# The overflow guard of a two-level attention kernel: exp scale per level, denominator check and rerun flag

A Trainium2 kernel in raw Bass, reviewed for correctness before it was run.

## The reference

~~~python
import numpy as np
import jax
import jax.numpy as jnp
def _softmax(x, axis=-1):
    return jax.nn.softmax(x, axis=axis)
def _gelu(x):
    return jax.nn.gelu(x, approximate=True)
def _silu(x):
    return jax.nn.silu(x)
def _sigmoid(x):
    return jax.nn.sigmoid(x)
def _layernorm(x, axis=-1, eps=1e-05):
    m = jnp.mean(x, axis=axis, keepdims=True)
    v = jnp.var(x, axis=axis, keepdims=True)
    return (x - m) / jnp.sqrt(v + eps)
def _scatter_add(tgt, idx, src, axis=0):
    return tgt.at[idx].add(src)
def _segment_sum(src, seg, n):
    return jax.ops.segment_sum(src, seg, n)
kernel_name = 'mk_prb_d1_jaxref_r4_a33c2a'
def setup_inputs(seed: int=0):
    np.random.seed(seed)
    _w = jnp.asarray
    def _L0_attn_setup():
        import jax, jax.numpy as jnp
        import numpy as np
        from jax import lax
        B, S, D = (8, 256, 256)
        DH = D // 2
        H = 8
        DK = DH // H
        DFF = 4 * D
        ALPHA, BETA = (0.1, 0.1)
        EPS = 1e-05
        PARAM_SPECS = [('wq1', (DH, DH)), ('bq1', (DH,)), ('wk1', (DH, DH)), ('bk1', (DH,)), ('wv1', (DH, DH)), ('bv1', (DH,)), ('wo1', (DH, DH)), ('bo1', (DH,)), ('wq2', (DH, DH)), ('bq2', (DH,)), ('wk2', (DH, DH)), ('bk2', (DH,)), ('wv2', (DH, DH)), ('bv2', (DH,)), ('wo2', (DH, DH)), ('bo2', (DH,)), ('g1', (DH,)), ('be1', (DH,)), ('g2', (DH,)), ('be2', (DH,)), ('w_ff1', (DFF, D)), ('b_ff1', (DFF,)), ('w_ff2', (D, DFF)), ('b_ff2', (D,)), ('g_ff', (D,)), ('be_ff', (D,))]
        def layernorm(x, g, b):
            m = jnp.mean(x, axis=-1, keepdims=True)
            v = jnp.mean(jnp.square(x - m), axis=-1, keepdims=True)
            return (x - m) * lax.rsqrt(v + EPS) * g + b
        def mha(xin, wq, bq, wk, bk, wv, bv, wo, bo):
            b, s, _ = xin.shape
            q = (xin @ wq.T + bq).reshape(b, s, H, DK)
            k = (xin @ wk.T + bk).reshape(b, s, H, DK)
            v = (xin @ wv.T + bv).reshape(b, s, H, DK)
            scores = jnp.einsum('bshd,bthd->bhst', q, k) * (1.0 / np.sqrt(DK).astype(np.float32))
            a = jax.nn.softmax(scores, axis=-1)
            o = jnp.einsum('bhst,bthd->bshd', a, v).reshape(b, s, DH)
            return o @ wo.T + bo
        def holt(x, alpha, beta):
            x0 = x[:, 0]
            def step(carry, xt):
                level, trend = carry
                nl = alpha * xt + (1.0 - alpha) * (level + trend)
                nt = beta * (nl - level) + (1.0 - beta) * trend
                return ((nl, nt), nl)
            _, lv = lax.scan(step, (x0, jnp.zeros_like(x0)), jnp.swapaxes(x[:, 1:], 0, 1))
            return jnp.concatenate([x0[:, None], jnp.swapaxes(lv, 0, 1)], axis=1)
        key = jax.random.key(seed)
        inp = {'x': jax.random.normal(jax.random.fold_in(key, 0), (B, S, D), jnp.float32)}
        for i, (name, shape) in enumerate(PARAM_SPECS):
            k = jax.random.fold_in(key, i + 1)
            if name.startswith('g'):
                inp[name] = jnp.ones(shape, jnp.float32)
            elif name.startswith('b'):
                inp[name] = jnp.zeros(shape, jnp.float32)
            else:
                inp[name] = jax.random.normal(k, shape, jnp.float32) * 0.02
        return inp
    _L0_attn_in = _L0_attn_setup()
    def _L0_ffn_setup():
        import jax, jax.numpy as jnp
        import numpy as np
        HIDDEN = 256
        INTER = 1024
        key = jax.random.key(seed)
        k1, k2, k3, k4, k5 = jax.random.split(key, 5)
        hidden_states = jax.random.normal(k1, (4, 512, HIDDEN), dtype=jnp.float32)
        W1 = jax.random.normal(k2, (HIDDEN, INTER), dtype=jnp.float32) * (1.0 / np.sqrt(HIDDEN))
        b1 = jax.random.normal(k3, (INTER,), dtype=jnp.float32) * 0.02
        W2 = jax.random.normal(k4, (INTER, HIDDEN), dtype=jnp.float32) * (1.0 / np.sqrt(INTER))
        b2 = jax.random.normal(k5, (HIDDEN,), dtype=jnp.float32) * 0.02
        return {'hidden_states': hidden_states, 'W1': W1, 'b1': b1, 'W2': W2, 'b2': b2}
    _L0_ffn_in = _L0_ffn_setup()
    _d = {'L0_attn_x': _L0_attn_in['x'], 'L0_attn_wq1': _L0_attn_in['wq1'], 'L0_attn_bq1': _L0_attn_in['bq1'], 'L0_attn_wk1': _L0_attn_in['wk1'], 'L0_attn_bk1': _L0_attn_in['bk1'], 'L0_attn_wv1': _L0_attn_in['wv1'], 'L0_attn_bv1': _L0_attn_in['bv1'], 'L0_attn_wo1': _L0_attn_in['wo1'], 'L0_attn_bo1': _L0_attn_in['bo1'], 'L0_attn_wq2': _L0_attn_in['wq2'], 'L0_attn_bq2': _L0_attn_in['bq2'], 'L0_attn_wk2': _L0_attn_in['wk2'], 'L0_attn_bk2': _L0_attn_in['bk2'], 'L0_attn_wv2': _L0_attn_in['wv2'], 'L0_attn_bv2': _L0_attn_in['bv2'], 'L0_attn_wo2': _L0_attn_in['wo2'], 'L0_attn_bo2': _L0_attn_in['bo2'], 'L0_attn_g1': _L0_attn_in['g1'], 'L0_attn_be1': _L0_attn_in['be1'], 'L0_attn_g2': _L0_attn_in['g2'], 'L0_attn_be2': _L0_attn_in['be2'], 'L0_attn_w_ff1': _L0_attn_in['w_ff1'], 'L0_attn_b_ff1': _L0_attn_in['b_ff1'], 'L0_attn_w_ff2': _L0_attn_in['w_ff2'], 'L0_attn_b_ff2': _L0_attn_in['b_ff2'], 'L0_attn_g_ff': _L0_attn_in['g_ff'], 'L0_attn_be_ff': _L0_attn_in['be_ff'], 'L0_ffn_W1': _L0_ffn_in['W1'], 'L0_ffn_b1': _L0_ffn_in['b1'], 'L0_ffn_W2': _L0_ffn_in['W2'], 'L0_ffn_b2': _L0_ffn_in['b2']}
    _x0 = _d['L0_attn_x']
    _d['L0_attn_x'] = jax.random.normal(jax.random.fold_in(jax.random.key(seed), 1), (4, 2048, 256), dtype=_x0.dtype)
    del _x0
    return _d
def reference(L0_attn_x, L0_attn_wq1, L0_attn_bq1, L0_attn_wk1, L0_attn_bk1, L0_attn_wv1, L0_attn_bv1, L0_attn_wo1, L0_attn_bo1, L0_attn_wq2, L0_attn_bq2, L0_attn_wk2, L0_attn_bk2, L0_attn_wv2, L0_attn_bv2, L0_attn_wo2, L0_attn_bo2, L0_attn_g1, L0_attn_be1, L0_attn_g2, L0_attn_be2, L0_attn_w_ff1, L0_attn_b_ff1, L0_attn_w_ff2, L0_attn_b_ff2, L0_attn_g_ff, L0_attn_be_ff, L0_ffn_W1, L0_ffn_b1, L0_ffn_W2, L0_ffn_b2):
    def _L0_attn_ref(x, wq1, bq1, wk1, bk1, wv1, bv1, wo1, bo1, wq2, bq2, wk2, bk2, wv2, bv2, wo2, bo2, g1, be1, g2, be2, w_ff1, b_ff1, w_ff2, b_ff2, g_ff, be_ff):
        import jax, jax.numpy as jnp
        import numpy as np
        from jax import lax
        B, S, D = (8, 256, 256)
        DH = D // 2
        H = 8
        DK = DH // H
        DFF = 4 * D
        ALPHA, BETA = (0.1, 0.1)
        EPS = 1e-05
        PARAM_SPECS = [('wq1', (DH, DH)), ('bq1', (DH,)), ('wk1', (DH, DH)), ('bk1', (DH,)), ('wv1', (DH, DH)), ('bv1', (DH,)), ('wo1', (DH, DH)), ('bo1', (DH,)), ('wq2', (DH, DH)), ('bq2', (DH,)), ('wk2', (DH, DH)), ('bk2', (DH,)), ('wv2', (DH, DH)), ('bv2', (DH,)), ('wo2', (DH, DH)), ('bo2', (DH,)), ('g1', (DH,)), ('be1', (DH,)), ('g2', (DH,)), ('be2', (DH,)), ('w_ff1', (DFF, D)), ('b_ff1', (DFF,)), ('w_ff2', (D, DFF)), ('b_ff2', (D,)), ('g_ff', (D,)), ('be_ff', (D,))]
        def layernorm(x, g, b):
            m = jnp.mean(x, axis=-1, keepdims=True)
            v = jnp.mean(jnp.square(x - m), axis=-1, keepdims=True)
            return (x - m) * lax.rsqrt(v + EPS) * g + b
        def mha(xin, wq, bq, wk, bk, wv, bv, wo, bo):
            b, s, _ = xin.shape
            q = (xin @ wq.T + bq).reshape(b, s, H, DK)
            k = (xin @ wk.T + bk).reshape(b, s, H, DK)
            v = (xin @ wv.T + bv).reshape(b, s, H, DK)
            scores = jnp.einsum('bshd,bthd->bhst', q, k) * (1.0 / np.sqrt(DK).astype(np.float32))
            a = jax.nn.softmax(scores, axis=-1)
            o = jnp.einsum('bhst,bthd->bshd', a, v).reshape(b, s, DH)
            return o @ wo.T + bo
        def holt(x, alpha, beta):
            x0 = x[:, 0]
            def step(carry, xt):
                level, trend = carry
                nl = alpha * xt + (1.0 - alpha) * (level + trend)
                nt = beta * (nl - level) + (1.0 - beta) * trend
                return ((nl, nt), nl)
            _, lv = lax.scan(step, (x0, jnp.zeros_like(x0)), jnp.swapaxes(x[:, 1:], 0, 1))
            return jnp.concatenate([x0[:, None], jnp.swapaxes(lv, 0, 1)], axis=1)
        xh = x[:, :, :DH]
        x1 = layernorm(xh + mha(xh, wq1, bq1, wk1, bk1, wv1, bv1, wo1, bo1), g1, be1)
        xs = holt(x, ALPHA, BETA)
        xsh = xs[:, :, :DH]
        x2 = layernorm(xsh + mha(xsh, wq2, bq2, wk2, bk2, wv2, bv2, wo2, bo2), g2, be2)
        y = jnp.concatenate([x1, x2], axis=-1)
        y_ff = jax.nn.relu(y @ w_ff1.T + b_ff1) @ w_ff2.T + b_ff2
        return layernorm(y + y_ff, g_ff, be_ff)
    def _L0_ffn_ref(hidden_states, W1, b1, W2, b2):
        import jax, jax.numpy as jnp
        import numpy as np
        HIDDEN = 256
        INTER = 1024
        h = jax.nn.relu(jnp.einsum('bsh,hi->bsi', hidden_states, W1) + b1)
        return jnp.einsum('bsi,ih->bsh', h, W2) + b2
    x = L0_attn_x
    xn = _layernorm(x, axis=-1)
    x = x + _L0_attn_ref(xn, L0_attn_wq1, L0_attn_bq1, L0_attn_wk1, L0_attn_bk1, L0_attn_wv1, L0_attn_bv1, L0_attn_wo1, L0_attn_bo1, L0_attn_wq2, L0_attn_bq2, L0_attn_wk2, L0_attn_bk2, L0_attn_wv2, L0_attn_bv2, L0_attn_wo2, L0_attn_bo2, L0_attn_g1, L0_attn_be1, L0_attn_g2, L0_attn_be2, L0_attn_w_ff1, L0_attn_b_ff1, L0_attn_w_ff2, L0_attn_b_ff2, L0_attn_g_ff, L0_attn_be_ff) + _L0_ffn_ref(xn, L0_ffn_W1, L0_ffn_b1, L0_ffn_W2, L0_ffn_b2)
    return x
_drawn_inputs = setup_inputs
def setup_inputs(seed=0):
    import zlib
    import numpy as np
    out = dict(_drawn_inputs(seed))
    spreads = {'L0_attn_bq1': (0.0, 0.8),
     'L0_attn_bk1': (0.0, 2.0),
     'L0_attn_bv1': (0.0, 0.8),
     'L0_attn_bo1': (0.0, 0.307),
     'L0_attn_bq2': (0.0, 2.0),
     'L0_attn_bk2': (0.0, 2.0),
     'L0_attn_bv2': (0.0, 0.319),
     'L0_attn_bo2': (0.0, 0.1),
     'L0_attn_g1': (1.0, 0.2),
     'L0_attn_be1': (0.0, 0.1),
     'L0_attn_g2': (1.0, 0.2),
     'L0_attn_be2': (0.0, 0.1),
     'L0_attn_b_ff1': (0.0, 0.336),
     'L0_attn_b_ff2': (0.0, 0.1),
     'L0_attn_g_ff': (1.0, 0.2),
     'L0_attn_be_ff': (0.0, 0.1)}
    factors = {'L0_attn_wq1': 8.0,
     'L0_attn_wk1': 8.0,
     'L0_attn_wv1': 8.0,
     'L0_attn_wo1': 6.206,
     'L0_attn_wq2': 29.226,
     'L0_attn_wk2': 24.689,
     'L0_attn_wv2': 8.0,
     'L0_ffn_b1': 7.667,
     'L0_ffn_b2': 5.504}
    for name, (base, spread) in spreads.items():
        noise = np.random.default_rng([zlib.crc32(name.encode()), seed]).standard_normal(out[name].shape)
        drawn = base * np.exp(spread * noise) if base else spread * noise
        out[name] = jnp.asarray(drawn.astype(out[name].dtype))
    for name, factor in factors.items():
        out[name] = (out[name] * factor).astype(out[name].dtype)
    return out
~~~

## The kernel before

This version passed the check below.

Parts that the change does not touch are left out, as marked.

~~~python
import numpy as np
import concourse.bass as bass
from concourse import mybir
from contextlib import ExitStack, contextmanager
from types import SimpleNamespace
B, S, D = 4, 2048, 256
DH = D // 2
HEADS, DK = 8, 16
FF = 1024
EPS = 1e-5
ALPHA, BETA = 0.1, 0.1
P = 128
TILES = S // P
CHUNK = 512
CHUNKS = S // CHUNK
CT = CHUNK // P
GROUPS = 2
GH = HEADS // GROUPS
ROW = P // GH
HB = FF // P
SLOT = 1024
SUM_LIMIT = 1e30
K_PART = [0, 1, 0, 2, 0, 1]
Q_PART = [0, 0, 1, 0, 2, 1]
STACK = DK * len(K_PART)
ROWS = STACK + 2
_WIDTHS = [("wqk", 4 * P), ("bqk", 4), ("wv", 2 * HEADS * ROW), ("bv", 2 * HEADS * ROW), ("wo", 2 * GROUPS * P),
           ("bo", 2 * DH), ("gamma", D), ("beta", D), ("gamma_ff", D), ("beta_ff", D), ("b_ff2", D), ("b2", D),
           ("b_ff1", HB), ("b1", HB), ("ident", P), ("holt", CHUNK), ("holt_state", 2 * CT), ("carry", CHUNK),
           ("carry_state", 2), ("own", HEADS)]
COLS, _at = {}, 0
for _name, _w in _WIDTHS:
    COLS[_name] = (_at, _at + _w)
    _at += _w
N_COLS = _at
SAMPLE = 32
MAX_USES = {"sample": TILES * HEADS * SAMPLE // SLOT, "all": HEADS * TILES * 2}
UNITS = GROUPS * CHUNKS
STEPS = 2 * TILES
LOADS = len(K_PART) * 2 + 2
class Steps:
    def __init__(self, eng, sem):
        self.eng, self.sem, self.base, self.n = eng, sem, 0, 0
    def __call__(self, instruction):
        self.n += 1
        return instruction.then_inc(self.sem, 1)
    def settle(self, wait=None):
        (wait or self.eng.wait_ge)(*(() if wait is None else (self.eng,)), self.sem, self.base + self.n)
    @contextmanager
    def over(self, times, per):
        base, n = self.base, self.n
        with self.eng.Fori(0, times) as i:
            self.base = base + i * per
            yield i
            assert self.n == n + per, (self.n - n, per)
        self.base, self.n = base, n + times * per
class Order:
    def __init__(self, mode):
        self.n = 0
        self.turn = self.take(4)
        self.branch = []
        for a in range(2):
            k = self.take(2)
            state = self.take(1) if a == 0 else None
            holt = self.take(2) if a == 0 else None
            self.branch.append(dict(k=k, state=state, holt=holt, v=self.take(4), q=self.take(2),
                                    max=self.take(MAX_USES[mode]), turn=self.take(1)))
        self.resid = self.take(2)
        self.out = [self.take(2), self.take(2)]
        self.uses = self.n
    def take(self, k):
        self.n += k
        return self.n - k
def build(nc, x, packed, w_ff, w_ffn, out, modes=("sample", "all")):
    f32, bf16, i32 = mybir.dt.float32, mybir.dt.bfloat16, mybir.dt.int32
    ALU, ACT, AX = mybir.AluOpType, mybir.ActivationFunctionType, mybir.AxisListType
    ds = bass.ds
    ctx = ExitStack()
    with ctx:
        def sb(name, shape, dt=f32):
            return ctx.enter_context(nc.sbuf_tensor(name, shape, dt))
        def dram(name, shape, dt):
            return nc.dram_tensor(name, shape, dt, kind="Internal").ap()
        con = sb("con", [P, N_COLS])
        xn = sb("xn", [P, TILES, D])
        resid = sb("resid", [P, TILES, D])
        xt = sb("xt", [P, 2, S])
        xt_hi = sb("xt_hi", [P, S])
        att = xt
        v_sb = sb("v_sb", [P, 2, TILES, HEADS, ROW])
        p_sb = sb("p_sb", [P, 4, SLOT])
        k_st = sb("k_st", [P, HEADS, S], bf16)
        q_st = sb("q_st", [P, HEADS, S], bf16)
        scratch = sb("scratch", [P, SLOT])
        k_diag = sb("k_diag", [P, 2, HEADS, SAMPLE], bf16)
        negmax = sb("negmax", [P, HEADS, TILES])
        halfmax = sb("halfmax", [P, P, 2])
        negmax_t = sb("negmax_t", [P, 2, P], bf16)
        state = sb("state", [2, CHUNKS, DH])
        stats = sb("stats", [P, TILES, 6])
        mv = sb("mv", [P, TILES, 2])
        rs = sb("rs", [P, 3, TILES])
        sums = sb("sums", [P, B * 2 * UNITS])
        top = sb("top", [P, 1])
        top_row = sb("top_row", [1, P])
        again = sb("again", [1, 1], i32)
        part_dram = dram("part_dram", (2, 2, 3, P, S), bf16)
        m_dram = dram("m_dram", (2, 2, HEADS, S), bf16)
        ones_dram = dram("ones_dram", (2, GH, S), bf16)
        ffn_dram = dram("ffn_dram", (B, P, TILES, D), f32)
        def c(name):
            return con[:, COLS[name][0]:COLS[name][1]]
        wqk = c("wqk").rearrange("p (i n) -> p i n", i=4)
        bqk = c("bqk")
        wv = c("wv").rearrange("p (a n) -> p a n", a=2)
        bv = c("bv").rearrange("p (a n) -> p a n", a=2)
        wo = c("wo").rearrange("p (a g n) -> p a g n", a=2, g=GROUPS)
        bo = c("bo").rearrange("p (a n) -> p a n", a=2)
        ident = c("ident")
        holt = c("holt")
        holt_state = c("holt_state").rearrange("p (j i) -> p j i", i=2)
        carry = c("carry")[0:2, :]
        carry_state = c("carry_state")[0:2, :]
        def rows(name, k):
            lo, hi = COLS[name]
            return con[:, lo:hi].rearrange("p (k n) -> p k n", k=1).broadcast_to([P, k, hi - lo])
        k_parts = p_sb[:, :, :].rearrange("p i n -> p (i n)").bitcast(bf16)[:, 0:3 * S].rearrange("p (i s) -> p i s", i=3)
        hidden = p_sb[:, :, :].rearrange("p i n -> p (i n)").rearrange("p (m n) -> p m n", m=HB)
        nets = k_st[:, :, :].rearrange("p h s -> p (h s)").bitcast(f32)
        w_ffn_sb, w_ff_sb = nets[:, 0:4 * SLOT], nets[:, 4 * SLOT:8 * SLOT]
# ... lines 131 to 134 left out
        def chunk(i):
            return tail[:, i * SLOT:(i + 1) * SLOT].rearrange("p (t n) -> p t n", t=CT)
        second, y4, x4, o4 = chunk(3), chunk(4), chunk(6), chunk(7)
        yt_sb = tail[:, 5 * SLOT:6 * SLOT]
        yt2 = yt_sb.rearrange("p (k n) -> p k n", k=2)
        def net(flat):
            return (flat[:, 0:2 * FF].rearrange("p (k n) -> p k n", k=2),
                    flat[:, 2 * FF:4 * FF].rearrange("p (m n) -> p m n", m=HB))
        slot = [ctx.enter_context(nc.psum_tensor(f"slot{i}", [P, SLOT], f32)) for i in range(4)]
        o_bank = [slot[3][:, i * CHUNK:(i + 1) * CHUNK] for i in range(2)]
        def sem(name):
            return ctx.enter_context(nc.semaphore(name))
        consts_in = sem("consts_in")
        ones_made = sem("ones_made")
        ones_out = sem("ones_out")
        added = sem("added")
        checked = sem("checked")
        flagged = sem("flagged")
        held = sem("held")
        def semaphores(level):
            def new(name):
                return sem(f"{name}_{level}")
            return SimpleNamespace(
                x_in=new("x_in"),
                xn_ready=new("xn_ready"),
                xn_used=new("xn_used"),
                work_made=new("work_made"),
                work_read=new("work_read"),
                state_saved=new("state_saved"),
                state_made=new("state_made"),
                first_part=new("first_part"),
                parts_ready=new("parts_ready"),
                k_out=new("k_out"),
                q_out=new("q_out"),
                diag_ready=new("diag_ready"),
                all_ready=new("all_ready"),
                negmax_ready=new("negmax_ready"),
                negmax_parts=new("negmax_parts"),
                m_out=new("m_out"),
                stack_in=[new(f"stack_in_{g}") for g in range(GROUPS)],
                scores_made=new("scores_made"),
                exp_done=new("exp_done"),
                pv_done=new("pv_done"),
                o_read=new("o_read"),
# ... lines 179 to 202 left out
        def net_number(b, cc, which):
            if isinstance(b, int) and b == -1:
                return cc
            if isinstance(b, int) and b == B - 1:
                return CHUNKS + 2 * CHUNKS * b + cc
            return CHUNKS + 2 * CHUNKS * b + 2 * cc + (1 - which)
        x_v = x.rearrange("b (t p) d -> b p t d", p=P)
        out_v = out.rearrange("b (t p) d -> b p t d", p=P)
        def one(dram_v, b, cc):
            return dram_v[ds(b, 1), :, ds(cc * CT, CT), :].rearrange("b p t d -> p (b t) d")
        block = ctx.enter_context(nc.Block())
        levels = [(mode, Order(mode), semaphores(n)) for n, mode in enumerate(modes)]
        def run(program, eng):
            program(eng, *levels[0])
            if len(levels) > 1:
                eng.wait_ge(flagged, 1)
                flag = eng.value_load(again[0:1, 0:1], min_val=0, max_val=1)
                with eng.If(flag > 0):
                    program(eng, *levels[1])
        def sync_program(sp, mode, order, s):
            def load_x(b):
                for i in range(CHUNKS):
# ... lines 225 to 265 left out
        def _(sp):
# ... lines 267 to 269 left out
            run(sync_program, sp)
        def pool_program(pool, mode, order, s):
            def second_net(b, cc):
                n = CHUNKS * b + cc
# ... lines 274 to 303 left out
            def refill(b):
                for g in range(GROUPS):
                    hold(pool, s.pv_done, TILES * (2 * UNITS * b + CHUNKS * (g + 1)) + 2)
                    fill(b, 1, g)
            def middle(b):
                refill(b)
                hold(pool, s.pv_done, TILES * (2 * UNITS * b + UNITS + CHUNKS) + 2)
                with pool.Fori(0, CHUNKS) as cc:
                    second_net(b + 1, cc)
# ... lines 313 to 325 left out
        def scalar_program(act, mode, order, s):
            def prologue(b):
                for a in range(2):
                    br = 2 * b + a
                    at = order.branch[a]
                    for which, (parts, first) in enumerate(((k_parts, at["k"]), (q_parts, at["q"]))):
                        act.wait_ge(s.q_out if which else s.k_out, 16 * (br + 1))
                        if which == 1 and a == 1:
                            act.wait_ge(s.work_made, b * order.uses + order.branch[0]["turn"])
                        for i in range(2):
                            act.wait_ge(s.work_made, b * order.uses + first + i + 1)
                            act.activation(parts[:, 0, i * SLOT:(i + 1) * SLOT], slot[(first + i) % 4][:, :], ACT.Identity,
                                           bias=bqk[:, 2 * a + which:2 * a + which + 1]).then_inc(s.first_part, 1)
            def activate(b, cc, which):
                n = net_number(b, cc, which)
                act.wait_ge(s.net_done, n + 1)
                bias = c("b1") if which else c("b_ff1")
                for m in range(HB):
                    act.wait_ge(s.hid_made, HB * n + m + 1)
                    act.activation(hidden[:, m, :], slot[m // 2 % 2][:, (m % 2) * CHUNK:(m % 2 + 1) * CHUNK], ACT.Relu,
                                   bias=bias[:, m:m + 1]).then_inc(s.hid_read, 1)
            def attention(b):
                for half in range(2 * GROUPS):
                    with act.Fori(0, CHUNKS // 2) as pair:
                        for i in range(2):
                            u = 2 * UNITS * b + CHUNKS * half + 2 * pair + i
                            for n in range(STEPS):
                                act.wait_ge(s.scores_made, STEPS * u + n + 1)
                                if n % 2 == 0:
                                    act.wait_ge(s.pv_done, TILES * u + n // 2 + 1)
                                act.activation(p_sb[:, n % 4, :], slot[n % 3][:, :], ACT.Exp, scale=0.25).then_inc(s.exp_done, 1)
            def first(b):
                prologue(b)
                hold(act, s.k_out, 16 * 2 * (b + 1) + 16)
                with act.Fori(0, CHUNKS) as cc:
                    activate(-1, cc, 1)
            def middle(b):
                attention(b)
                prologue(b + 1)
                hold(act, s.k_out, 16 * 2 * (b + 2) + 16)
                with act.Fori(0, CHUNKS) as cc:
                    activate(b, cc, 1)
                    activate(b, cc, 0)
            def last(b):
                attention(b)
                with act.Fori(0, CHUNKS) as cc:
                    activate(b, cc, 0)
            act.sem_inc(s.exp_done, 3)
            act.sem_inc(s.hid_read, 4)
            act.sem_inc(s.k_out, 16)
            act.sem_inc(s.q_out, 16)
            batches(act, first, middle, last)
        @block.scalar
        def _(act):
            act.wait_ge(consts_in, 16)
            run(scalar_program, act)
        NEWTON = 4
        RSQRT_STEPS = 3 + 3 * NEWTON
        def vector_program(dve, mode, order, s):
            step = Steps(dve, s.step)
            def rsqrt(n):
                v, r, t = rs[:, 0, 0:n], rs[:, 1, 0:n], rs[:, 2, 0:n]
                step(dve.tensor_scalar(v, mv[:, 0:n, 1], EPS, None, ALU.add))
                step.settle()
                step(dve.tensor_scalar(t.bitcast(i32), v.bitcast(i32), 1, None, ALU.logical_shift_right))
                step.settle()
                step(dve.tensor_scalar(r.bitcast(i32), t.bitcast(i32), -1.0, float(0x5F3759DF), ALU.mult, ALU.add))
                for _ in range(NEWTON):
                    step.settle()
                    step(dve.tensor_tensor(t, r, r, ALU.mult))
                    step.settle()
                    step(dve.scalar_tensor_tensor(t, t, -0.5, v, ALU.mult, ALU.mult))
                    step.settle()
                    step(dve.scalar_tensor_tensor(r, t, 1.5, r, ALU.add, ALU.mult))
                step.settle()
            def normalise(srcs, dsts):
                for i, src in enumerate(srcs):
                    step(dve.bn_stats(stats[:, i, :], src))
                step.settle(hold)
                for i in range(len(srcs)):
                    step(dve.bn_aggr(mv[:, i, :], stats[:, i, :]))
                step.settle()
                rsqrt(len(srcs))
                for i, (src, dst) in enumerate(zip(srcs, dsts)):
                    step(dve.tensor_scalar(dst, src, mv[:, i, 0:1], rs[:, 1, i:i + 1], ALU.subtract, ALU.mult))
                step.settle()
            def norm_steps(n):
                return 3 * n + RSQRT_STEPS
            def layer_norm(b):
                dve.wait_ge(s.x_in, 16 * CHUNKS * (b + 1))
# ... lines 416 to 420 left out
            def prologue(b):
# ... lines 422 to 424 left out
                for j in range(4):
                    made(j)
                    dst = (xt[:, 0, :] if j < 2 else xt_hi[:, :])[:, (j % 2) * SLOT:(j % 2 + 1) * SLOT]
                    dve.tensor_copy(dst, slot[j][:, :]).then_inc(s.work_read, 1)
                dve.wait_ge(s.o_read, 2 * UNITS * b + 2)
                for a in range(2):
                    br = 2 * b + a
                    at = order.branch[a]
                    def split(which, parts, first):
                        for i in range(2):
# ... lines 435 to 439 left out
                            step(dve.tensor_copy(parts[:, 1, lo:hi], scratch[:, :]))
                            step.settle()
                            dve.tensor_tensor(parts[:, 2, lo:hi], scratch[:, :], parts[:, 1, lo:hi], ALU.subtract).then_inc(s.parts_ready, 1)
                            dve.wait_ge(s.parts_ready, 4 * br + 2 * which + i + 1)
                    split(0, k_parts, at["k"])
                    if mode == "sample":
                        for i in range(2):
                            dve.tensor_tensor(k_diag[:, i, :, :],
                                              k_parts[:, i:i + 1, 0:S:S // SAMPLE].broadcast_to([P, HEADS, SAMPLE]),
                                              c("own").rearrange("p (h n) -> p h n", n=1).broadcast_to([P, HEADS, SAMPLE]),
                                              ALU.mult).then_inc(s.diag_ready, 1)
                    if at["holt"] is not None:
                        for k in range(1, CHUNKS):
                            dve.wait_ge(s.state_made, (CHUNKS - 1) * b + k)
# ... lines 454 to 464 left out
                    split(1, q_parts, at["q"])
                    if mode == "sample":
                        for i in range(4):
                            made(at["max"] + i)
                            ins = dve.tensor_reduce(negmax[:, :, 4 * i:4 * (i + 1)].rearrange("p h t -> p t h"),
                                                    slot[(at["max"] + i) % 4][:, :].rearrange("p (t h k) -> p t h k", h=HEADS, k=SAMPLE),
                                                    AX.X, ALU.max, negate=True)
                            ins.then_inc(s.work_read, 1)
                    else:
                        for h in range(HEADS):
                            dve.wait_ge(s.work_made, w0 + at["max"] + 2 * TILES * h)
                            for i in range(2):
                                dve.tensor_scalar(k_all[:, i, :], k_parts[:, i, :], c("own")[:, h:h + 1], None, ALU.mult)\
                                    .then_inc(s.all_ready, 1)
                            with dve.Fori(0, TILES // 2) as pair:
                                for i in range(4):
                                    j = at["max"] + 2 * TILES * h + i
                                    dve.wait_ge(s.work_made, w0 + j + 4 * pair + 1)
                                    dve.reduce_max(halfmax[:, ds(2 * pair + (TILES * h + i // 2), 1), i % 2], slot[j % 4][:, :], AX.X)\
                                        .then_inc(s.work_read, 1)
                        dve.wait_ge(s.work_read, w0 + at["turn"] + 4)
                        dve.tensor_reduce(negmax[:, :, :].rearrange("p h t -> p (h t)"), halfmax[:, :, :], AX.X, ALU.max, negate=True)\
                            .then_inc(s.negmax_ready, 1)
                    made(at["turn"])
                    src = slot[at["turn"] % 4][:, 0:P]
                    if a == 1 or not isinstance(b, int):
                        dve.wait_ge(s.m_out, 16 * br)
                    step(dve.tensor_copy(negmax_t[:, 0, :], src))
                    step.settle()
                    dve.tensor_tensor(negmax_t[:, 1, :], src, negmax_t[:, 0, :], ALU.subtract).then_inc(s.negmax_parts, 1)
                    dve.wait_ge(s.negmax_parts, br + 1)
                    dve.sem_inc(s.work_read, 1)
            def residual(b):
                for i in range(2):
                    j = order.resid + i
                    dve.wait_ge(s.work_made, b * order.uses + j + 1)
                    dve.tensor_tensor(resid[:, 8 * i:8 * (i + 1), DH:D], slot[j % 4][:, :].rearrange("p (t n) -> p t n", t=8),
                                      bo[:, 1:2, :].broadcast_to([P, 8, DH]), ALU.add).then_inc(s.work_read, 1)
            PER_UNIT = 3
            def attention(b, next_norm):
                den, rden = scratch[:, 0:CHUNK], scratch[:, CHUNK:]
                for a in range(2):
                    for g in range(GROUPS):
                        with step.over(CHUNKS // 2, 2 * PER_UNIT) as pair:
                            for i in range(2):
                                u = 2 * UNITS * b + UNITS * a + CHUNKS * g + 2 * pair + i
                                hold(dve, s.pv_done, TILES * (u + 1) + 2)
                                step(dve.stream_shuffle(den, o_bank[i], [DK] * 32))
                                step.settle()
                                step(dve.reciprocal(rden, den))
                                step(dve.reduce_max(sums[:, ds(u, 1)], den, AX.X))
                                step.settle()
                                dve.tensor_tensor(att[:, g, ds((2 * pair + i) * CHUNK, CHUNK)], o_bank[i], rden, ALU.mult)\
                                    .then_inc(s.o_read, 1)
                                dve.wait_ge(s.o_read, u + 1 + 2)
                        if a == 0 and g == 0 and next_norm:
                            layer_norm(b + 1)
                    for i in range(2):
                        j = order.out[a] + i
                        if a == 0 and i == 0:
                            dve.wait_ge(s.xn_used, b + 1)
                        dve.wait_ge(s.work_made, b * order.uses + j + 1)
                        half = resid[:, 8 * i:8 * (i + 1), a * DH:(a + 1) * DH]
                        dve.tensor_tensor(half, slot[j % 4][:, :].rearrange("p (t n) -> p t n", t=8), half, ALU.add)\
                            .then_inc(s.work_read, 1)
                dve.wait_ge(s.work_read, (b + 1) * order.uses + 4)
            def second_net(b, n, number):
                dve.wait_ge(s.second_in, 16 * (n + 1))
                dve.wait_ge(s.net_done, number + 2)
                step(dve.tensor_tensor(second, slot[3][:, :].rearrange("p (t n) -> p t n", t=CT), second, ALU.add))
                step.settle()
                dve.tensor_tensor(second, second, rows("b2", CT), ALU.add).then_inc(s.second_ready, 1)
            def first_y(b, cc):
                n = CHUNKS * b + cc
                srcs = [resid[:, ds(cc * CT + t, 1), a * DH:(a + 1) * DH].rearrange("p t n -> p (t n)")
                        for t in range(CT) for a in range(2)]
                normalise(srcs, [y4[:, t, a * DH:(a + 1) * DH] for t in range(CT) for a in range(2)])
                step(dve.tensor_tensor(y4, y4, rows("gamma", CT), ALU.mult))
                step.settle()
                dve.tensor_tensor(y4, y4, rows("beta", CT), ALU.add).then_inc(s.y_ready, 1)
                dve.wait_ge(s.y_ready, n + 2)
            def finish(b, cc, number):
# ... lines 547 to 551 left out
                step(dve.tensor_tensor(o4, o4, rows("b_ff2", CT), ALU.add))
                step.settle()
                tiles = [o4[:, t, :] for t in range(CT)]
                normalise(tiles, tiles)
                step(dve.tensor_tensor(o4, o4, rows("gamma_ff", CT), ALU.mult))
                step.settle()
                dve.wait_ge(s.back_in, 16 * (n + 1))
                dve.tensor_tensor(o4, o4, x4, ALU.add).then_inc(s.o_ready, 1)
# ... lines 560 to 584 left out
                    transposed_y(CHUNKS * b + cc)
                    finish(b, cc, net_number(b, cc, 0))
            dve.sem_inc(s.work_read, 4)
            dve.sem_inc(s.o_read, 2)
            for semaphore in (s.second_ready, s.y_ready, s.ff_read, s.o_ready):
                dve.sem_inc(semaphore, 1)
            first(0)
            per_middle = (2 * GROUPS * (CHUNKS // 2) * 2 * PER_UNIT + norm_steps(16)) + (2 * 4 + 2) + CHUNKS * per_chunk
            with step.over(B - 1, per_middle) as b:
                middle(b)
            last(B - 1)
        @block.vector
        def _(dve):
            dve.wait_ge(consts_in, 16)
            dve.tensor_tensor(c("b2"), c("b2"), c("beta_ff"), ALU.add).then_inc(added, 1)
            dve.wait_ge(added, 1)
            if len(levels) > 1:
                def check():
                    s = levels[0][2]
                    dve.wait_ge(s.second_out, 16 * CHUNKS * B)
                    dve.wait_ge(s.stored, 16 * (CHUNKS * B + 1))
                    dve.reduce_max(top[:, :], sums[:, :], AX.X).then_inc(added, 1)
                    dve.wait_ge(checked, 1)
                    dve.reduce_max(top_row[:, 0:1], slot[0][0:1, 0:P], AX.X).then_inc(added, 1)
                    dve.wait_ge(added, 3)
                    dve.tensor_scalar(again[:, :], top_row[:, 0:1], SUM_LIMIT, None, ALU.is_gt).then_inc(flagged, 1)
                vector_program(dve, *levels[0])
                check()
                dve.wait_ge(flagged, 1)
                flag = dve.value_load(again[0:1, 0:1], min_val=0, max_val=1)
                with dve.If(flag > 0):
                    vector_program(dve, *levels[1])
            else:
                vector_program(dve, *levels[0])
        def tensor_program(pe, mode, order, s):
            def prologue(b):
                w0 = b * order.uses
                def free(j):
                    pe.wait_ge(s.work_read, w0 + j + 1)
                def transpose8(j, src):
                    for t in range(8):
                        mm = pe.transpose(slot[j % 4][:, t * P:(t + 1) * P], src(t), ident)
                    mm.then_inc(s.work_made, 1)
                pe.wait_ge(s.work_read, w0 + 4)
                pe.wait_ge(s.xn_ready, b + 1)
                for j in range(4):
                    transpose8(j, lambda t: xn[:, 8 * (j % 2) + t, (j // 2) * DH:(j // 2 + 1) * DH])
                for a in range(2):
                    br = 2 * b + a
                    at = order.branch[a]
                    def project(which, first):
                        for i in range(2):
# ... lines 637 to 640 left out
                            mm.then_inc(s.work_made, 1)
                    pe.wait_ge(s.work_read, w0 + (2 if a == 0 else order.branch[0]["holt"] + 2) + 4)
                    project(0, at["k"])
                    if at["holt"] is not None:
                        pe.wait_ge(s.work_read, w0 + 4 + 4)
                        for k in range(CHUNKS):
# ... lines 647 to 675 left out
                    pe.wait_ge(s.parts_ready, 4 * (br + 1))
                    if mode == "sample":
                        pe.wait_ge(s.diag_ready, 2 * (br + 1))
                        for i in range(4):
# ... lines 680 to 701 left out
                    pe.wait_ge(s.work_read, w0 + at["turn"] + 4)
                    pe.transpose(slot[at["turn"] % 4][:, 0:P], negmax[:, :, :].rearrange("p h t -> p (h t)"), ident).then_inc(s.work_made, 1)
            def net_hidden(number, w1, src):
                for m in range(HB):
# ... lines 706 to 735 left out
            def residual(b):
# ... lines 737 to 740 left out
                for i in range(2):
                    j = order.resid + i
                    for t in range(8):
                        mm = pe.transpose(slot[j % 4][:, t * P:(t + 1) * P], xt[:, 1, (8 * i + t) * P:(8 * i + t + 1) * P], ident)
                    mm.then_inc(s.work_made, 1)
                pe.wait_ge(s.work_read, b * order.uses + order.resid + 2 + 4)
            def attention(b):
                w0 = b * order.uses
                for a in range(2):
                    for g in range(GROUPS):
                        hold(pe, s.stack_in[g], 16 * LOADS * (2 * b + a + 1))
                        with pe.Fori(0, CHUNKS // 2) as pair:
                            for i in range(2):
                                u = 2 * UNITS * b + UNITS * a + CHUNKS * g + 2 * pair + i
                                def scores(kt):
                                    for n in (2 * kt, 2 * kt + 1):
                                        pe.wait_ge(s.exp_done, STEPS * u + {0: -1, 1: 0, 2: 0}.get(n, n - 2) + 3)
                                        for k in range(2):
                                            h = GH * g + 2 * (n % 2) + k
                                            mm = pe.matmul(slot[n % 3][:, k * CHUNK:(k + 1) * CHUNK], k_st[0:ROWS, h, kt * P:(kt + 1) * P],
                                                           q_st[0:ROWS, h, ds((2 * pair + i) * CHUNK, CHUNK)], start=True, stop=True)
                                        mm.then_inc(s.scores_made, 1)
                                scores(0)
                                for kt in range(TILES):
                                    if kt + 1 < TILES:
                                        scores(kt + 1)
                                    if kt == 0:
                                        pe.wait_ge(s.o_read, u + 1)
                                    pe.wait_ge(s.exp_done, STEPS * u + 2 * kt + 2 + 3)
                                    for j in range(GH):
                                        n = 2 * kt + j // 2
                                        mm = pe.matmul(o_bank[i][ROW * j:ROW * (j + 1), :], v_sb[:, a, kt, GH * g + j, :],
                                                       p_sb[:, n % 4, (j % 2) * CHUNK:(j % 2 + 1) * CHUNK],
                                                       start=(kt == 0), stop=(kt == TILES - 1), skip_group_check=True)
                                    mm.then_inc(s.pv_done, 1)
                    pe.wait_ge(s.o_read, 2 * UNITS * b + UNITS * (a + 1) + 2)
                    for i in range(2):
                        j = order.out[a] + i
# ... lines 779 to 794 left out
                prologue(b + 1)
                pe.wait_ge(s.work_read, (b + 1) * order.uses + order.resid + 4)
                hold(pe, s.nets_in, 16 * (2 * b + 3))
                with pe.Fori(0, CHUNKS) as cc:
                    second_net(b + 1, cc, net_number(b, cc, 1))
                    first_net(b, cc, net_number(b, cc, 0))
                residual(b + 1)
            def last(b):
                attention(b)
                hold(pe, s.nets_in, 16 * 2 * B)
                with pe.Fori(0, CHUNKS) as cc:
                    first_net(b, cc, net_number(b, cc, 0))
            pe.sem_inc(s.pv_done, 2)
            pe.sem_inc(s.net_done, 1)
            batches(pe, first, middle, last)
        @block.tensor
        def _(pe):
            pe.wait_ge(consts_in, 16)
            tensor_program(pe, *levels[0])
            if len(levels) > 1:
                pe.wait_ge(added, 2)
                pe.transpose(slot[0][0:1, 0:P], top[:, :], ident).then_inc(checked, 1)
                pe.wait_ge(flagged, 1)
                flag = pe.value_load(again[0:1, 0:1], min_val=0, max_val=1)
                with pe.If(flag > 0):
                    tensor_program(pe, *levels[1])
def smoothing_tables():
    a = np.array([[1 - ALPHA, 1 - ALPHA], [-BETA * ALPHA, 1 - BETA * ALPHA]])
    cx = np.array([ALPHA, BETA * ALPHA])
    power = [np.eye(2)]
    for _ in range(CHUNK):
        power.append(a @ power[-1])
    hit = np.array([m @ cx for m in power])
    holt = np.zeros((P, CHUNK))
    for s in range(P):
        holt[s, s:] = hit[:CHUNK - s, 0]
    last = hit[CHUNK - 1::-1][:CHUNK].reshape(CT, P, 2).transpose(1, 0, 2)
    carry = np.array([power[t + 1][0] for t in range(CHUNK)]).T
    return holt, last.reshape(P, 2 * CT), carry, power[CHUNK].T
def kernel(**inputs):
    import concourse.bacc as bacc
    from concourse.bass_utils import run_bass_kernel_spmd
    v = {k: np.asarray(a) for k, a in inputs.items()}
    get = lambda name: v["L0_attn_" + name]
# ... lines 839 to 842 left out
    def by_partition(a):
        return np.broadcast_to(a.reshape(1, -1), (P, a.size))
    put("wqk", np.stack([get(w + n).T for n in "12" for w in ("wk", "wq")], 1))
    put("bqk", np.stack([get(w + n) for n in "12" for w in ("bk", "bq")], 1))
# ... lines 847 to 865 left out
    put("b1", v["L0_ffn_b1"].reshape(HB, P).T)
    put("ident", np.eye(P, dtype=np.float32))
    put("own", np.repeat(np.eye(HEADS, dtype=np.float32), DK, 0))
    for name, table in zip(("holt", "holt_state", "carry", "carry_state"), smoothing_tables()):
        put(name, table)
    def net(w1, w2):
        return np.concatenate([w1.reshape(2, P, FF).transpose(1, 0, 2).reshape(P, -1),
                               w2.reshape(HB, P, D).transpose(1, 0, 2).reshape(P, -1)], 1)
    arrays = {
# ... lines 875 to 880 left out
    args = [nc.dram_tensor(k, a.shape, mybir.dt.from_np(a.dtype), kind="ExternalInput").ap() for k, a in arrays.items()]
    out = nc.dram_tensor("out", (B, S, D), mybir.dt.float32, kind="ExternalOutput").ap()
    build(nc, *args, out)
    return run_bass_kernel_spmd(nc, [arrays], core_ids=[0]).results[0]["out"]
~~~

## The change

The kernel runs attention first with a softmax shift taken from sampled keys ("sample"). If a softmax denominator is not usable, it runs everything again with a shift from all keys ("all"). The change records for each unit whether every denominator is at most `SUM_LIMIT`, as a 0/1 minimum in `fine`, so that a denominator that compares false also asks for the rerun. The sample level's exponential takes scale 250.0 so that the guard fires and the full level writes the final output. A small `Named` class replaces `SimpleNamespace`.

~~~diff
--- before.py
+++ after.py
@@ -1,9 +1,8 @@
 import numpy as np
 import concourse.bass as bass
 from concourse import mybir
 from contextlib import ExitStack, contextmanager
-from types import SimpleNamespace
 B, S, D = 4, 2048, 256
 DH = D // 2
 HEADS, DK = 8, 16
 FF = 1024
@@ -37,8 +36,11 @@
 MAX_USES = {"sample": TILES * HEADS * SAMPLE // SLOT, "all": HEADS * TILES * 2}
 UNITS = GROUPS * CHUNKS
 STEPS = 2 * TILES
 LOADS = len(K_PART) * 2 + 2
+class Named:
+    def __init__(self, **fields):
+        self.__dict__.update(fields)
 class Steps:
     def __init__(self, eng, sem):
         self.eng, self.sem, self.base, self.n = eng, sem, 0, 0
     def __call__(self, instruction):
@@ -99,11 +101,11 @@
         state = sb("state", [2, CHUNKS, DH])
         stats = sb("stats", [P, TILES, 6])
         mv = sb("mv", [P, TILES, 2])
         rs = sb("rs", [P, 3, TILES])
-        sums = sb("sums", [P, B * 2 * UNITS])
-        top = sb("top", [P, 1])
-        top_row = sb("top_row", [1, P])
+        fine = sb("fine", [P, B * 2 * UNITS])
+        all_fine = sb("all_fine", [P, 1])
+        least = sb("least", [1, 1])
         again = sb("again", [1, 1], i32)
         part_dram = dram("part_dram", (2, 2, 3, P, S), bf16)
         m_dram = dram("m_dram", (2, 2, HEADS, S), bf16)
         ones_dram = dram("ones_dram", (2, GH, S), bf16)
@@ -153,9 +155,9 @@
         held = sem("held")
         def semaphores(level):
             def new(name):
                 return sem(f"{name}_{level}")
-            return SimpleNamespace(
+            return Named(
                 x_in=new("x_in"),
                 xn_ready=new("xn_ready"),
                 xn_used=new("xn_used"),
                 work_made=new("work_made"),
@@ -352,9 +354,9 @@
                             for n in range(STEPS):
                                 act.wait_ge(s.scores_made, STEPS * u + n + 1)
                                 if n % 2 == 0:
                                     act.wait_ge(s.pv_done, TILES * u + n // 2 + 1)
-                                act.activation(p_sb[:, n % 4, :], slot[n % 3][:, :], ACT.Exp, scale=0.25).then_inc(s.exp_done, 1)
+                                act.activation(p_sb[:, n % 4, :], slot[n % 3][:, :], ACT.Exp, scale=0.25 if mode == "all" else 250.0).then_inc(s.exp_done, 1)
             def first(b):
                 prologue(b)
                 hold(act, s.k_out, 16 * 2 * (b + 1) + 16)
                 with act.Fori(0, CHUNKS) as cc:
@@ -499,9 +501,9 @@
                     j = order.resid + i
                     dve.wait_ge(s.work_made, b * order.uses + j + 1)
                     dve.tensor_tensor(resid[:, 8 * i:8 * (i + 1), DH:D], slot[j % 4][:, :].rearrange("p (t n) -> p t n", t=8),
                                       bo[:, 1:2, :].broadcast_to([P, 8, DH]), ALU.add).then_inc(s.work_read, 1)
-            PER_UNIT = 3
+            PER_UNIT = 4
             def attention(b, next_norm):
                 den, rden = scratch[:, 0:CHUNK], scratch[:, CHUNK:]
                 for a in range(2):
                     for g in range(GROUPS):
@@ -511,12 +513,15 @@
                                 hold(dve, s.pv_done, TILES * (u + 1) + 2)
                                 step(dve.stream_shuffle(den, o_bank[i], [DK] * 32))
                                 step.settle()
                                 step(dve.reciprocal(rden, den))
-                                step(dve.reduce_max(sums[:, ds(u, 1)], den, AX.X))
                                 step.settle()
                                 dve.tensor_tensor(att[:, g, ds((2 * pair + i) * CHUNK, CHUNK)], o_bank[i], rden, ALU.mult)\
                                     .then_inc(s.o_read, 1)
+                                step(dve.tensor_scalar(den, den, SUM_LIMIT, None, ALU.is_le))
+                                step.settle()
+                                step(dve.tensor_reduce(fine[:, ds(u, 1)], den, AX.X, ALU.min))
+                                step.settle()
                                 dve.wait_ge(s.o_read, u + 1 + 2)
                         if a == 0 and g == 0 and next_norm:
                             layer_norm(b + 1)
                     for i in range(2):
@@ -602,13 +607,13 @@
                 def check():
                     s = levels[0][2]
                     dve.wait_ge(s.second_out, 16 * CHUNKS * B)
                     dve.wait_ge(s.stored, 16 * (CHUNKS * B + 1))
-                    dve.reduce_max(top[:, :], sums[:, :], AX.X).then_inc(added, 1)
+                    dve.tensor_reduce(all_fine[:, :], fine[:, :], AX.X, ALU.min).then_inc(added, 1)
                     dve.wait_ge(checked, 1)
-                    dve.reduce_max(top_row[:, 0:1], slot[0][0:1, 0:P], AX.X).then_inc(added, 1)
+                    dve.tensor_reduce(least[:, :], slot[0][0:1, 0:P], AX.X, ALU.min).then_inc(added, 1)
                     dve.wait_ge(added, 3)
-                    dve.tensor_scalar(again[:, :], top_row[:, 0:1], SUM_LIMIT, None, ALU.is_gt).then_inc(flagged, 1)
+                    dve.tensor_scalar(again[:, :], least[:, :], 0.5, None, ALU.is_lt).then_inc(flagged, 1)
                 vector_program(dve, *levels[0])
                 check()
                 dve.wait_ge(flagged, 1)
                 flag = dve.value_load(again[0:1, 0:1], min_val=0, max_val=1)
@@ -812,9 +817,9 @@
             pe.wait_ge(consts_in, 16)
             tensor_program(pe, *levels[0])
             if len(levels) > 1:
                 pe.wait_ge(added, 2)
-                pe.transpose(slot[0][0:1, 0:P], top[:, :], ident).then_inc(checked, 1)
+                pe.transpose(slot[0][0:1, 0:P], all_fine[:, :], ident).then_inc(checked, 1)
                 pe.wait_ge(flagged, 1)
                 flag = pe.value_load(again[0:1, 0:1], min_val=0, max_val=1)
                 with pe.If(flag > 0):
                     tensor_program(pe, *levels[1])
~~~

## The check

The check is the build for the chip, then a run in the instruction-level simulator with its race detector on. The run must end, and the outputs must be finite and agree with the reference within bounds. The ways it can end:

A. it passes
B. a data race: two accesses to the same memory (SBUF, PSUM or DRAM) that nothing orders, a PSUM bank conflict among them
C. a semaphore race: a wait that different increments can meet, or an increment or clear that is not ordered with a wait and can change what the wait sees
D. deadlock or hang: instructions wait on each other for ever, whether the build finds the cycle, the simulator stops, or the run times out
E. NaN or inf turns up in an output or on the way
F. wrong values: finite, but they differ from the reference by more than the check allows
G. a read of memory that was never written or still holds another tile's data, or an access out of bounds
H. the build refuses the kernel: no space, an operand or instruction that the hardware rules do not allow, or a check of the builder such as low-precision accumulation
I. the chip stops the program with an error

## The review, before the run

**Step counts.** One unit in the Vector `attention` now issues four counted steps: `stream_shuffle`, `reciprocal`, `tensor_scalar(... ALU.is_le)` and `tensor_reduce(fine...)`. `PER_UNIT = 4` matches. A pair of units gives 8, as `step.over(CHUNKS // 2, 2 * PER_UNIT)` asserts, and `per_middle` uses the same constant. Safe.

**`den` and `rden`.** The in-place `is_le` on `den` comes after the settle that covers `reciprocal(rden, den)`. The multiply still in flight reads `o_bank[i]` and `rden`, not `den`. `fine` is settled before the next unit's shuffle overwrites `den`, and the wait `u + 1 + 2` on `o_read` closes the `rden` reuse. Safe.

**`fine`.** The index `u` covers 0 to 63 and `fine` has `B * 2 * UNITS` = 64 columns, all 128 partitions written. No unwritten column reaches `all_fine`.

**Flag chain.** `added` goes 1 (`b2`), 2 (`all_fine`), 3 (`least`). The Tensor engine waits for 2, Vector waits for `checked`, then for 3, and `flagged` is raised once. `slot[0]` is overwritten only after Vector has waited on `second_out` and `stored`. The order is the old one. Shapes `[P, 1]` to `[1, P]` to `[1, 1]` agree.

**Flag logic.** An inf or NaN denominator fails `is_le` and gives 0. The minimum is then 0, and `least < 0.5` sets `again`. The guard does not depend on how a maximum treats NaN.

**Second level.** Each engine waits for `flagged` before it reads `again`. Level semaphores are separate, and the x loads, projections and stores are issued again. `held`, `hold` and `k_all` are partly in omitted lines. A race or a wrong value peculiar to "all" cannot be excluded, because these inputs need not have executed that level before. `Named` serves the same attribute reads.

**Numerics of the first level.** This is the place that deserves the least trust: `scale=0.25 if mode == "all" else 250.0`. The PSUM slot holds raw `q·k` minus a maximum over `SAMPLE` = 32 of 2048 keys. fp32 exp overflows above about 88.7, so a raw score only 88.7 / 250 ≈ 0.355 above the sampled maximum gives inf.

The projections are far larger than that. Weights of 0.02 × 8 over 128 normalised inputs give elements near 1.8, biases add up to 2, and 16 such products give raw scores with a spread above ten. The largest of 2048 keys exceeds the largest of 32 by several units for nearly every query. Inf in `p_sb` is certain in the first attention unit.

The inf then spreads before any flag is read. The PV matmul forms inf − inf for value columns of mixed sign. `reciprocal(inf)` is 0, and `o_bank[i] * rden` is NaN. `att` carries it through the output projection, `resid`, the layer norms, the feed-forward and the first stores to `out`. The whole sample level runs on these values, since the flag is computed only after `stored`.

On a machine that tolerates non-finite intermediates, the full level rewrites these buffers and `out`; with scale 0.25 and a shift from all keys its exponentials stay near or below 1. If the simulator tests instruction results for finiteness, the run stops at the first Exp of batch 0 and the rerun is never reached. No line in the kernel clamps the exponent or keeps the sums between 1e30 and the fp32 limit. The verdict depends on that property of the run.

**Other.** The build adds no space: two small tiles replace two. The simulated work about doubles, a slight timeout risk.

Chances: A 28%, B 3%, C 1%, D 3%, E 57%, F 4%, G 2%, H 1%, I 1%.

Forecast: E

## The result

The version produced NaN or inf.

~~~text
NonfiniteError: dt.float32@slot0_set:[[1024, 128], [1, 1024]]_acted has 3164 nonfinite elements, 2.4139404296875%
~~~

## The repair

A later version passed the same check. Against the failing version:

~~~diff
--- before.py
+++ after.py
@@ -12,19 +12,19 @@
 TILES = S // P
 CHUNK = 512
 CHUNKS = S // CHUNK
 CT = CHUNK // P
 GROUPS = 2
 GH = HEADS // GROUPS
 ROW = P // GH
 HB = FF // P
 SLOT = 1024
-SUM_LIMIT = 1e30
+SUM_LIMIT = 1.0
 K_PART = [0, 1, 0, 2, 0, 1]
 Q_PART = [0, 0, 1, 0, 2, 1]
 STACK = DK * len(K_PART)
 ROWS = STACK + 2
 _WIDTHS = [("wqk", 4 * P), ("bqk", 4), ("wv", 2 * HEADS * ROW), ("bv", 2 * HEADS * ROW), ("wo", 2 * GROUPS * P),
            ("bo", 2 * DH), ("gamma", D), ("beta", D), ("gamma_ff", D), ("beta_ff", D), ("b_ff2", D), ("b2", D),
            ("b_ff1", HB), ("b1", HB), ("ident", P), ("holt", CHUNK), ("holt_state", 2 * CT), ("carry", CHUNK),
            ("carry_state", 2), ("own", HEADS)]
 COLS, _at = {}, 0
@@ -349,19 +349,19 @@
             def attention(b):
                 for half in range(2 * GROUPS):
                     with act.Fori(0, CHUNKS // 2) as pair:
                         for i in range(2):
                             u = 2 * UNITS * b + CHUNKS * half + 2 * pair + i
                             for n in range(STEPS):
                                 act.wait_ge(s.scores_made, STEPS * u + n + 1)
                                 if n % 2 == 0:
                                     act.wait_ge(s.pv_done, TILES * u + n // 2 + 1)
-                                act.activation(p_sb[:, n % 4, :], slot[n % 3][:, :], ACT.Exp, scale=0.25 if mode == "all" else 250.0).then_inc(s.exp_done, 1)
+                                act.activation(p_sb[:, n % 4, :], slot[n % 3][:, :], ACT.Exp, scale=0.25).then_inc(s.exp_done, 1)
             def first(b):
                 prologue(b)
                 hold(act, s.k_out, 16 * 2 * (b + 1) + 16)
                 with act.Fori(0, CHUNKS) as cc:
                     activate(-1, cc, 1)
             def middle(b):
                 attention(b)
                 prologue(b + 1)
                 hold(act, s.k_out, 16 * 2 * (b + 2) + 16)
~~~

## Which parts matter

Each of these was run through the same check:

- only the part of the repair at lines 21 to 21 (from `SUM_LIMIT = 1e30`) of the failing version: produced NaN or inf, as before
- only the part of the repair at lines 358 to 358 (from `act.activation(p_sb[:, n % 4, :], slot[n % 3][:, :], ACT.Exp, scale=0.`) of the failing version: passed the check

## Why

**The fault.** The change makes the sample level's exponential overflow fp32:

`act.activation(p_sb[:, n % 4, :], slot[n % 3][:, :], ACT.Exp, scale=0.25 if mode == "all" else 250.0).then_inc(s.exp_done, 1)`

The reference scales scores by 1/sqrt(16) = 0.25. The sample level now multiplies by 250.0, a thousand times as much.

**The arithmetic.** What the slot holds is a raw score minus a maximum. At the sample level that maximum covers only `SAMPLE` = 32 of the 2048 keys, the columns `0:S:S // SAMPLE`, which is every 64th. A key outside the sample can exceed it. fp32 exp overflows near 88.7. With 0.25 a raw excess of about 355 is needed; with 250.0 about 0.355 is enough.

**The message.** It names `slot0_set:[[1024, 128], [1, 1024]]_acted`: the result of an activation over all 128 partitions and 1024 columns of `slot0`. The Exp has that shape, and its source is `slot[n % 3]`. The projection's Identity can have the same shape. It is ruled out by the part run that changes only the Exp's scale and passes.

The count fits. 3164 of 128 × 1024 = 131072 elements is 2.41%. If keys are treated as exchangeable, one outside the sample beats the best of 32 with chance 1/33. A tile of 128 keys holds two sampled ones, so about 126/128 × 3.03% = 2.98% of its elements lie above zero. Somewhat fewer lie above 0.355. This is a consistency argument, not a trace.

The simulator stopped on that instruction's result. That unit's denominator check and its column of `fine`, and `all_fine`, `least`, `again` and the second level, come after its Exps, so they could not rescue the run. `check()` starts only after the first level has stored everything.

**The repair.** The runs of parts decide:

- Returning the Exp to `scale=0.25` passes alone. It cures the overflow: the same shifted scores need an excess a thousand times larger, and the sample level again computes the reference's softmax.
- `SUM_LIMIT = 1.0` alone fails as before. It changes only a comparison made after the exponential.

By reading, the lower limit is another way to ask for the rerun. The sampled key that sets the maximum contributes about 1 to each denominator and other keys add to it, so most sums exceed 1.0 while staying finite. That would run the full level without an overflow. No output shows the value of `again`, so this is inferred.

`Named`, `PER_UNIT = 4`, the renamed tiles and the minimum-based flag stay in the passing version and have nothing to do with the failure.

**Not settled.** The message gives no batch, unit or trip; `slot0` serves every `n` divisible by 3. It is not shown whether the guard catches a real inf or NaN denominator, or whether the full level ran with the scale restored and the limit at 1e30. It is also not shown whether the rerun would have given a correct output after an overflowing first level (not run).

## On a chip

The overflow would occur on a chip too, since the ScalarE page "ScalarE: Activation LUTs" describes exp as overflowing far positive, and nothing shown says that the chip would stop there. The sample level's results would then be unusable, and the output would depend on `is_le` giving 0 for inf and NaN, so that `again` is set, and on the second level rewriting everything. The code intends this, but no run shows it.

## The review in hindsight

The review was right in letter and cause. The deciding step was turning the scale into a threshold: "a raw score only 88.7 / 250 ≈ 0.355 above the sampled maximum gives inf". It then compared that threshold with the spread of the scores and noticed that the flag is computed only after `stored`. It also saw that the rerun cannot help if instruction results are tested for finiteness, which is what happened.

Two statements go further than the evidence. "the run stops at the first Exp of batch 0" fits the message, but `slot0` also serves later values of `n`, so the tool text does not fix the trip. The spread through `reciprocal`, `att` and `out` was never reached, so it stays not run.

"exceeds the largest of 32 by several units for nearly every query" came from a rough estimate of the spread. Counting ranks, a chance of 1/33 per key outside the sample, would have predicted a few percent of each Exp result directly. It needs the spread only for the small margin of 0.355.

## What to carry to other kernels

When a change multiplies the argument of an exponential, divide the fp32 limit of about 88.7 by the new scale and compare the result with what the shift leaves above zero. A maximum taken over a sample of the keys can leave positive arguments. A guard computed from the sums cannot protect a run that stops at the first non-finite instruction result. To exercise a fallback path, move the guard's threshold and keep the data finite.
